# A change to a kernel

A Trainium2 kernel in raw Bass. Each change is traced through the code before it is run; then its result is given, and at the end why.

## The inputs

From the reference program:

~~~python
kernel_name = 'mk_metaformer_d1_conv_nchw96_r2_35d614'
~~~

The reference program's inputs, by name, type and shape:

~~~text
x: float32 [4, 48, 128, 128]
L0_conv_w_pc: float32 [12, 12, 3, 3]
L0_conv_w_in: float32 [254, 48, 1, 1]
L0_conv_fft_w: float32 [254, 1, 1, 8, 5]
L0_conv_w_out: float32 [48, 127, 1, 1]
L0_ffn_W1: float32 [192, 48]
L0_ffn_b1: float32 [192]
L0_ffn_W2: float32 [48, 192]
L0_ffn_b2: float32 [48]
~~~

## The kernel

This version passes the check below. Parts that the changes do not touch are left out, as marked.

~~~python
from contextlib import ExitStack
import numpy as np
import concourse.bass as bass
from concourse import mybir
F32 = mybir.dt.float32
F16 = mybir.dt.float16
F8 = mybir.dt.float8e5
ALU = mybir.AluOpType
ACT = mybir.ActivationFunctionType
AX_X = mybir.AxisListType.X
BATCH, CH, H, W = 4, 48, 128, 128
CC = CH // 4
HID2 = 2 * int(CH * 2.66)
HID = HID2 // 2
FF = 4 * CH
PATCH = 8
NF = PATCH * PATCH
# ... lines 18 to 23 left out
HALF = 64
SPAN = HALF + CH
XSPAN = 2 * CH
TSPAN = SPAN + 1
PW = W + 2
PR = H + 2
PLANE = BATCH * PR * PW
SROW = 2 * PATCH
CG = SROW // 2
# ... lines 33 to 36 left out
KSPAN = HALF + KC
KP = 2 * 3 * CC
def transform_constants():
# ... lines 40 to 65 left out
    return f32(fwd.reshape(PX, 2 * NF)), f32(inv.reshape(2 * NF, PX)), f32(sel), np.eye(128, dtype=np.float32)
def metaformer_kernel(nc, x, w_pc, w_in, fft_w, w_out, w1, b1, w2, b2, fwd_d, inv_d, sel_d, eye_d, out):
    with ExitStack() as ctx:
        def sb(name, shape, dt=F32):
            return ctx.enter_context(nc.sbuf_tensor(name, shape, dt))
        def sem(name):
            return ctx.enter_context(nc.semaphore(name))
        eye = sb("eye", [128, 128])
# ... lines 74 to 80 left out
        raw_w2 = sb("raw_w2", [CH, FF])
        raw_pc = sb("raw_pc", [KP, 3, CC])
        raw_b = sb("raw_b", [128, 3])
        b8 = sb("b8", [128, 3], F8)
        bq = sb("bq", [128, 3])
        win32 = sb("win32", [KC, HID2])
        win = sb("win", [128, 2, HID2], F16)
        wt32 = sb("wt32", [40, HID2])
        freq_w = sb("freq_w", [2 * NF, 2, HID2])
        wout = sb("wout", [HID, HALF])
        pc32 = sb("pc32", [KP, 3, CC])
        wpc = sb("wpc", [KP, 3, 32], F16)
        l1 = sb("l1", [128, 3, 128], F8)
        l1h = sb("l1h", [128, 3, 128], F16)
        eye8 = sb("eye8", [128, 128], F8)
        l2 = sb("l2", [128, 3, 128], F8)
# ... lines 97 to 109 left out
        cx = sb("cx", [CC * CG, 2, 2 * W])
        crm = sb("crm", [CC * CG, 2, 2, 2 * W])
        cz = sb("cz", [CC * CG, 2 * W])
        cz16 = sb("cz16", [CC * CG, 2, 2, 2, PW], F16)
        taps = sb("taps", [KP, SROW * PW], F16)
# ... lines 115 to 131 left out
        bank = [ctx.enter_context(nc.psum_tensor(f"misc{i}", [128, 512], F32)) for i in range(4)]
        mixp = [ctx.enter_context(nc.psum_tensor(f"mixp{i}", [128, 512], F32)) for i in range(2)]
        inva = ctx.enter_context(nc.psum_tensor("inva", [128, 512], F32))
        invb = ctx.enter_context(nc.psum_tensor("invb", [128, 512], F32))
        rm_d = nc.dram_tensor("rm_scratch", [2, 2, SROW, W], F32).ap()
        cz_d = nc.dram_tensor("cz_scratch", [2, CC, BATCH * PR, PW], F16).ap()
        eye_in = sem("eye_in")
        const_in = sem("const_in")
        bias_in = sem("bias_in")
# ... lines 141 to 147 left out
        cz_out = [sem(f"cz_out{p}") for p in range(2)]
        col_in = sem("col_in")
        out_stored = sem("out_stored")
        wT = sem("wT")
# ... lines 152 to 163 left out
        xord_ready = sem("xord_ready")
# ... lines 165 to 169 left out
        rmT_ready = sem("rmT_ready")
        tpix_ready = sem("tpix_ready")
        q16_ready = sem("q16_ready")
        hid16_ready = sem("hid16_ready")
        hid8_ready = sem("hid8_ready")
        y16_ready = sem("y16_ready")
        row_zeroed = sem("row_zeroed")
        small_set = sem("small_set")
        zeroed = sem("zeroed")
# ... lines 179 to 184 stand in the diff
        mr_ready = sem("mr_ready")
        lo_ready = sem("lo_ready")
        gmix_ready = sem("gmix_ready")
        h_ready = sem("h_ready")
        tch_ready = sem("tch_ready")
        mean2 = sem("mean2")
        stat2 = sem("stat2")
        qpix_ready = sem("qpix_ready")
        relu_ready = sem("relu_ready")
# ... lines 194 to 202 left out
        cz_ready = sem("cz_ready")
# ... lines 204 to 212 left out
        def upto(count, most=None):
            if not isinstance(count, int):
                return count
            return max(count if most is None else min(count, most), 0)
        FIRST, LAST = 8, STEPS - 8
        DRAIN = STEPS + 3
        OLDER, OLD, NEW = STEPS - 3, STEPS - 2, STEPS - 1
        UNROLL = 8
        def live(t, behind):
            u, c = t
            return (not isinstance(u, int)) or 0 <= c - behind < STEPS
        def at(t, behind):
            u, c = t
            return c - behind if isinstance(u, int) else UNROLL * u + (c - behind)
        def nth(t, behind):
            u, c = t
            return (c - behind) // 2 if isinstance(u, int) else UNROLL // 2 * u + (c - behind) // 2
        def ring(t, behind, size=2):
            return (t[1] - behind) % size
        def run(eng, step, setup=None, first=None):
# ... lines 233 to 238 left out
            for t in range(LAST, DRAIN):
                step((0, t))
        def image(n):
            return n // SPI
        halves = lambda t: t.rearrange("p i (j c) -> p (i j) c", j=2)
        channels = lambda b: b[:].rearrange("p (i c) -> p i c", c=HALF)[:, :, 0:CH]
        tiles = lambda t: t.rearrange("p (r i w) -> p i r w", r=PATCH, w=TW)
        by_step = lambda d: d.rearrange("b c (s j r) w -> b s j c (r w)", s=SPI, j=2)
        xv, ov = by_step(x), by_step(out)
# ... lines 248 to 253 stand in the diff
                n = at(t, behind)
                for j in range(2):
                    sp.dma_start(xin[CH * j:CH * j + CH, ring(t, behind), :],
                                 xv[image(n), n % SPI, j]).then_inc(x_in[ring(t, behind)], 16)
            def load_cx(t, behind):
                n = at(t, behind)
                sp.dma_start(cx[:, ring(t, behind)], x_rows[image(n), n % SPI, 0:CC])\
                  .then_inc(cx_in[ring(t, behind)], 16)
            def load_res(t, behind):
                n = at(t, behind)
                for j in range(2):
                    sp.dma_start(xres[HALF * j:HALF * j + CH, ring(t, behind), :],
                                 xv[image(n), n % SPI, j]).then_inc(xres_in[ring(t, behind)], 16)
            sp.dma_start(eye[:], eye_d).then_inc(eye_in, 16)
            load_x((0, 0), 0)
            load_cx((0, 0), 0)
            load_x((0, 0), -1)
# ... lines 271 to 275 left out
            sp.dma_start(raw_out[:], w_out.rearrange("o c a b -> o (c a b)")).then_inc(const_in, 16)
            sp.dma_start(raw_w1[:], w1.rearrange("(g p) c -> p g c", g=2)).then_inc(const_in, 16)
            sp.dma_start(raw_w2[:], w2).then_inc(const_in, 16)
            for dst, src in ((sel, sel_d), (fwd, fwd_d), (inv, inv_d)):
                sp.dma_start(dst[:], src).then_inc(const_in, 16)
            def setup():
                sp.wait_ge(zeroed, 1)
                with nc.allow_non_contiguous_dma(reason="small weights, once"):
                    for part in range(2):
# ... lines 285 to 290 stand in the diff
                sp.wait_ge(rm_in[ring(t, 0)], upto(32 * nth(t, 0)))
                sp.sem_inc(sp_held, 1)
                for kind in range(2):
                    for j in range(2):
                        q = (kind * 2 + j) * PAIRS
                        dst = rm_d[ring(t, 0), kind, j * PATCH:(j + 1) * PATCH]
                        sp.dma_start(dst.rearrange("r (i w) -> i r w", w=TW),
                                     rm_t[q:q + PAIRS, :].rearrange("i (r w) -> i r w", w=TW))\
                          .then_inc(rm_out, 16)
            def rows_in(t):
                a = at(t, 0)
                if isinstance(a, int) and a == 1:
                    sp.wait_ge(rm_out1, 64)
                else:
                    sp.wait_ge(rm_out, upto(64 * max(a, 1)))
                sp.wait_ge(csub, upto(a - 1))
                sp.sem_inc(sp_held, 1)
                for kind in range(2):
                    src = rm_d[ring(t, 0), kind].rearrange("(g q) w -> g (q w)", g=CG)
                    sp.dma_start(crm[:, ring(t, 0), kind, :], src.unsqueeze(0).to_broadcast([CC, CG, 2 * W]))\
                      .then_inc(rm_in[ring(t, 0)], 16)
# ... lines 312 to 318 stand in the diff
                if live(t, 3):
                    sp.wait_ge(tch_ready, upto(2 * (n - 1)))
                    sp.sem_inc(sp_held, 1)
                    load_res(t, 3)
# ... lines 323 to 328 stand in the diff
                    load_cx(t, 0)
                if early:
                    rows_in(t)
# ... lines 332 to 342 stand in the diff
                        sp.wait_ge(pads_out, 16 * 4)
                    for ahead in range(2):
                        sp.wait_ge(cz_out[ring(t, 2 - ahead)], upto(32 * (nth(t, 2 - ahead) + 1), 16 * STEPS))
                    sp.sem_inc(sp_held, 1)
                    sp.wait_ge(stream_done, upto(c))
                    sp.sem_inc(sp_held, 1)
                    src = bass.AP(cz_d.tensor, rows16(c) * PW, [[PLANE, 2 * CC], [PW, 3], [1, SROW * PW]])
                    sp.dma_start(taps[:], src).then_inc(col_in, 16)
                if live(t, 6):
                    sp.wait_ge(out_ready, upto(l + 1))
                    sp.sem_inc(sp_held, 1)
                    for j in range(2):
                        sp.dma_start(ov[image(l), l % SPI, j], ob[HALF * j:HALF * j + CH, :])\
                          .then_inc(out_stored, 16)
# ... lines 357 to 362 stand in the diff
                for j in range(2):
                    sp.dma_start(ov[image(l), l % SPI, j], done[HALF * j:HALF * j + CH, :]).then_inc(out_stored, 16)
            sp.wait_ge(out_stored, 32 * (STEPS + 1))
            for p in range(2):
                sp.wait_ge(cz_out[p], 16 * STEPS)
            sp.wait_ge(rm_out, 64 * (STEPS - 1))
            sp.wait_ge(rm_out1, 64)
        @block.tensor
        def _(pe):
            def setup():
                pe.wait_ge(const_in, 16 * (9 + 6))
                for g in range(2):
                    pe.transpose(inva[0:KC, g * HID:(g + 1) * HID], raw_in[:, g, :], eye[0:HID, 0:HID])
                    pe.transpose(inva[0:40, HID2 + g * HID:HID2 + (g + 1) * HID], raw_fft[:, g, :], eye[0:HID, 0:HID])
                pe.transpose(invb[0:HID, 0:CH], raw_out[:], eye[0:CH, 0:CH])
                for g in range(2):
                    pe.transpose(invb[0:CH, 64 + g * 96:64 + (g + 1) * 96], raw_w1[:, g, :], eye[0:96, 0:96])
                pe.transpose(mixp[0][0:128, 0:CH], raw_w2[:, 0:128], eye[0:CH, 0:CH])
                pe.transpose(mixp[0][0:64, 64:64 + CH], raw_w2[:, 128:FF], eye[0:CH, 0:CH]).then_inc(wT, 1)
                pe.wait_ge(wT_out, 1)
                pe.matmul(mixp[1][:, 0:HID2], sel[:], wt32[:], start=True, stop=True).then_inc(wT, 1)
            def mix(t, s):
                n = at(t, 3)
                if isinstance(t[0], int) and n == 0:
# ... lines 387 to 391 left out
                pair = bank if s == 1 else mixp
                for e in range(2):
                    for zpart, wpart in ((zh, 0), (zl, 0), (zh, 1), (zl, 1)):
                        for q in range(2):
                            r0 = HALF * q
                            mm = pe.matmul(pair[q][:, e * HID2:(e + 1) * HID2],
# ... lines 398 to 402 left out
            def inverse(t, behind, s, between=None):
# ... lines 404 to 413 left out
                for q in range(4):
                    mm = pe.matmul(invb[0:HID, q * PX:(q + 1) * PX], gmix[:, s % 2, q, HID:HID2], inv[:],
                                   start=True, stop=True, skip_group_check=True)
                mm.then_inc(inv_done, 1)
            def project(t, half, dst):
                m = at(t, 4)
                pe.wait_ge(h_ready, upto(4 * m + 2 * half + 2))
                for j in range(2):
                    mm = pe.matmul(dst[HALF * j:HALF * j + HALF, :], wout[:], hbuf[:, half, j, :, :],
                                   start=True, stop=True, skip_group_check=True)
                mm.then_inc(proj_done, 1)
            def stream(t):
                a, c, n, m = (at(t, d) for d in (0, 2, 3, 4))
                if isinstance(t[0], int) and c == 0:
                    pe.wait_ge(set_done, 1)
# ... lines 429 to 432 left out
                if live(t, 0) and not (isinstance(t[0], int) and a == 0):
# ... lines 434 to 438 left out
                        w0 = 2 * TW * g + dx
                        src = rows[:, :, w0:w0 + 2 * TW].rearrange("p r (i w) -> p i r w", w=TW)
                        mm = pe.matmul(bank[3][32 * g:32 * g + 32, :], wpc[:, dx, :], src,
                                       start=(dx == 0), stop=(dx == 2), skip_group_check=True)
                mm.then_inc(stream_done, 1)
            def convolve(t):
                c = at(t, 2)
                pe.wait_ge(convs_ready, upto(c + 1))
# ... lines 447 to 456 stand in the diff
                pe.wait_ge(mr_ready, upto(a + 1))
                pe.wait_ge(mr_half, upto(a + 1))
                if isinstance(t[0], int):
                    pe.wait_ge(lo_ready, upto(2 * n + 2))
                pe.wait_ge(rmT_ready, upto(a))
                pe.wait_ge(tsq_ready, upto(2 * m + 2))
                pe.transpose(bank[3][0:32, 0:128], rm[:].rearrange("p a j i -> p (a j i)"), eye[:])\
                  .then_inc(rmT_done, 1)
            def hidden(t, c, g, dst):
                r0, r1 = ((0, CH), (HALF, SPAN), (0, SPAN))[g]
                pe.matmul(dst[:], l1h[r0:r1, g, :], q16[r0:r1, 4 * c:4 * c + 4, :], start=True, stop=True,
                          skip_group_check=True).then_inc(hid_done, 1)
            def second_layer(t):
                n, l = at(t, 3), at(t, 6)
                pair = mixp
# ... lines 472 to 474 left out
                for c in range(2):
                    for g in range(2):
                        r0 = HALF * g
                        pe.matmul(pair[c][r0:r0 + HALF, :], l2[:, g, r0:r0 + HALF], hid8[:, 3 * c + g, :],
                                  start=True, stop=False, skip_group_check=True)
                for c in range(2):
# ... lines 481 to 483 left out
                    for r0 in (0, HALF):
                        mm = pe.matmul(pair[c][r0:r0 + HALF, :], l2[:, 2, r0:r0 + HALF], hid8[:, 3 * c + 2, :],
                                       start=False, stop=True, skip_group_check=True)
                    mm.then_inc(y_done, 1)
            def turn_tokens(t):
                a, n, k, l = (at(t, d) for d in (0, 3, 5, 6))
                peeled = not FIRST <= t[1] < LAST
                pe.wait_ge(qpix_ready, upto(k + 1))
                pe.wait_ge(gmix_ready, upto(8 * n + 4, 8 * STEPS))
                if peeled:
# ... lines 494 to 500 left out
            def turn_rest(t):
                m = at(t, 4)
                pe.wait_ge(tch_ready, upto(2 * m + 2))
                for i in range(PAIRS):
                    mm = pe.transpose(bank[2 + i // 4][:, (i % 4) * 128:(i % 4) * 128 + TSPAN],
                                      tch[0:TSPAN, ring(t, 4, 4), i, :], eye[0:TSPAN, 0:TSPAN])
                    if i % 4 == 3:
                        mm.then_inc(tT_done, 1)
            def drain():
                def project_half(half, dst):
                    for j in range(2):
                        mm = pe.matmul(dst[HALF * j:HALF * j + HALF, :], wout[:], hbuf[:, half, j, :, :],
                                       start=True, stop=True, skip_group_check=True)
                    mm.then_inc(proj_done, 1)
                def turn_rest_half(half, dst):
                    pe.wait_ge(tch_ready, 2 * NEW + half + 1)
                    for i in range(4):
                        mm = pe.transpose(dst[:, i * 128:i * 128 + TSPAN], tch[0:TSPAN, NEW % 4, 4 * half + i, :],
                                          eye[0:TSPAN, 0:TSPAN])
                    mm.then_inc(tT_done, 1)
                def turn_tokens_half(half, dst):
                    for i in range(4):
                        mm = pe.matmul(dst[:, i * PX:(i + 1) * PX], qpix[:, 4 * half + i, :], eye8[:],
                                       start=True, stop=True, skip_group_check=True)
                    mm.then_inc(qT_done, 1)
                def first_layer(k, c, dst):
                    pe.wait_ge(q16_ready, 2 * k + c + 1)
                    for g in range(3):
                        hidden(t, c, g, dst[g])
                def second_layer_half(c, dst):
                    for g in range(2):
                        r0 = HALF * g
                        pe.matmul(dst[r0:r0 + HALF, :], l2[:, g, r0:r0 + HALF], hid8[:, 3 * c + g, :],
                                  start=True, stop=False, skip_group_check=True)
                    for r0 in (0, HALF):
                        mm = pe.matmul(dst[r0:r0 + HALF, :], l2[:, 2, r0:r0 + HALF], hid8[:, 3 * c + 2, :],
# ... lines 537 to 542 left out
                def between():
                    pe.wait_ge(hid8_ready, 6 * OLDER + 3)
                    second_layer_half(0, mixp[0])
# ... lines 546 to 552 left out
                project_half(1, mixp[1])
                pe.wait_ge(hid8_ready, 6 * OLD)
                pe.wait_ge(y16_ready, 2 * OLDER + 1)
                second_layer_half(1, mixp[0])
                pe.wait_ge(tpix_ready, 2 * NEW + 1)
                pe.wait_ge(tsq_ready, 2 * NEW + 1)
                first_layer(OLD, 0, (bank[0], bank[2], invb))
# ... lines 560 to 562 left out
                first_layer(OLD, 1, (bank[1], inva, mixp[1]))
# ... lines 564 to 570 left out
                first_layer(NEW, 0, (bank[2], invb, bank[3]))
# ... lines 572 to 574 left out
                second_layer_half(0, mixp[0])
# ... lines 576 to 579 left out
                first_layer(NEW, 1, (bank[0], mixp[1], bank[1]))
# ... lines 581 to 591 left out
                second_layer_half(1, invb)
            def step(t):
                a, n, m, k, l = (at(t, d) for d in (0, 3, 4, 5, 6))
                peeled = not FIRST <= t[1] < LAST
                if peeled:
# ... lines 597 to 606 left out
                if live(t, 0):
                    if not peeled:
                        pe.wait_ge(hid16_ready, upto(6 * l + 5))
                    if peeled and a == 0:
                        pe.wait_ge(eye_in, 16)
                    pe.wait_ge(xord_ready, upto(a + 1))
                    for i in range(PAIRS):
                        mm = pe.transpose(bank[i // 4][:, (i % 4) * 128:(i % 4) * 128 + XSPAN],
                                          xord[:, i * PX:(i + 1) * PX], eye[0:XSPAN, 0:XSPAN])
                        if i % 4 == 3:
                            mm.then_inc(xT_done, 1)
                    if peeled and a == 1:
                        rows(t, 1)
                if live(t, 3):
                    if not peeled:
                        pe.wait_ge(rmT_ready, upto(a))
                    pe.wait_ge(conv_read, upto(n + 1))
                    pe.wait_ge(zpix_ready, upto(n + 1))
                    for i in range(PAIRS):
                        if i == 4:
                            pe.wait_ge(xsq_ready, upto(2 * a + 1, 2 * STEPS))
                        mm = pe.matmul(bank[(3, 0)[i // 4]][0:KSPAN, (i % 4) * PX:(i % 4 + 1) * PX],
                                       zpix[:, ring(t, 3), i, 0:KSPAN], fwd[:], start=True, stop=True,
                                       skip_group_check=True)
                        if i % 4 == 3:
                            mm.then_inc(coef_done, 1)
# ... lines 633 to 640 stand in the diff
                    mix(t, 1)
                if live(t, 4):
                    pe.wait_ge(lo_ready, upto(2 * n + 1, 2 * STEPS))
                    project(t, 0, bank[3])
                    pe.wait_ge(hid16_ready, upto(6 * l + 6))
                    project(t, 1, bank[2])
                if live(t, 6):
                    second_layer(t)
                if live(t, 3):
                    inverse(t, 3, 0)
                if live(t, 5):
                    turn_tokens(t)
                if live(t, 4):
                    turn_rest(t)
                if live(t, 3):
                    pe.wait_ge(y16_ready, upto(2 * l + 2))
# ... lines 657 to 662 stand in the diff
                    hidden(t, 0, 2, bank[2])
                turn = live(t, 0) and not (peeled and a == 0)
                if live(t, 3):
# ... lines 666 to 675 stand in the diff
                        keep_busy(2)
                if live(t, 3):
                    mix(t, 3)
                if live(t, 5):
                    pe.wait_ge(hid16_ready, upto(6 * k + 2))
                    hidden(t, 1, 0, bank[0])
                    hidden(t, 1, 1, bank[1])
                    pe.wait_ge(hid16_ready, upto(6 * k + 3))
                    hidden(t, 1, 2, bank[2])
                if live(t, 2):
                    convolve(t)
                    if peeled and a == 2:
                        keep_busy(3)
# ... lines 689 to 693 left out
        def _(act):
# ... lines 695 to 699 left out
            def accumulators(t, c, groups):
                k = at(t, 5)
                for g in groups:
                    act.wait_ge(hid_done, upto(6 * k + 3 * c + g + 1))
                    act.wait_ge(hid8_ready, upto(6 * (k - 1) + 3 * c + g + 1))
                    act.activation(hid16[:, 3 * c + g, :], bank[g][:], ACT.Copy).then_inc(hid16_ready, 1)
            def activations(k, c, groups):
                for g in groups:
# ... lines 708 to 711 left out
                    act.activation(hid8[:, 3 * c + g, :], hid16[:, 3 * c + g, :], ACT.Copy, saturate=False)\
                       .then_inc(hid8_ready, 1)
            def rows(t, behind):
                a = at(t, behind)
                second = isinstance(a, int) and a == 1
# ... lines 717 to 719 left out
                act.activation((rm_t1 if second else rm_t)[:], bank[3][0:32, 0:128], ACT.Copy).then_inc(rmT_ready, 1)
            def rows_out(t, behind):
                a = at(t, behind)
                act.wait_ge(rmT_ready, upto(a + 1))
                rows_of, sent = (rm_t1, rm_out1) if a == 1 else (rm_t, rm_out)
                for kind in range(2):
                    for j in range(2):
                        q = (kind * 2 + j) * PAIRS
                        dst = rm_d[ring(t, behind), kind, j * PATCH:(j + 1) * PATCH]
# ... lines 729 to 743 stand in the diff
                act.wait_ge(xT_done, upto(2 * a))
                act.activation(xord[:].rearrange("p (i r w) -> p i r w", r=PATCH, w=TW),
                                tiles(xin[:, ring(t, behind), :]), ACT.Copy).then_inc(xord_ready, 1)
            act.wait_ge(row_zeroed, 1)
            for part in range(2):
                for r in (0, PR - 1):
                    images = cz_d[part].rearrange("c (b r) w -> c b r w", b=BATCH)
                    act.dma_start(images[:, :, r, :], zero_row[0:CC, :].unsqueeze(1).to_broadcast([CC, BATCH, PW]))\
                      .then_inc(pads_out, 16)
            order_x((0, 0), 0)
            def tokens(t):
                k = at(t, 5)
                for q in range(2):
                    act.wait_ge(qT_done, upto(2 * k + q + 1))
                    act.wait_ge(hid_done, upto(6 * k))
                    act.activation(q16[:, 4 * q:4 * q + 4, :].rearrange("p i c -> p (i c)"),
                                   bank[q][0:SPAN, :], ACT.Copy)\
                       .then_inc(q16_ready, 1)
            def rest(t):
                m = at(t, 4)
                for q in range(2):
# ... lines 765 to 769 left out
                    act.activation(tpix[:, 4 * q:4 * q + 4, 0:TSPAN], src, ACT.Copy).then_inc(tpix_ready, 1)
# ... lines 771 to 774 left out
            def sums(t, halves_of):
                l = at(t, 6)
                pair = mixp
                act.wait_ge(out_ready, upto(l))
                for q in halves_of:
                    act.wait_ge(y_done, upto(2 * l + q + 1))
                    act.activation(y16[:, 4 * q:4 * q + 4, :].rearrange("p i c -> p (i c)"),
                                   pair[q][0:SPAN, :], ACT.Copy).then_inc(y16_ready, 1)
            def drain():
                def convert(k, c, g, tile=None):
                    act.wait_ge(relu_ready, 6 * k + 3 * c + g + 1)
                    act.wait_ge(y_done, 2 * (k - 1) + c + 1)
                    act.activation(hid8[:, 3 * c + g, :], hid16[:, 3 * c + g, :], ACT.Copy, saturate=False)\
                       .then_inc(hid8_ready, 1)
                def rest_half(half, src):
# ... lines 790 to 794 left out
                    act.activation(tpix[:, 4 * half:4 * half + 4, 0:TSPAN],
                                   src[:].rearrange("p (i c) -> p i c", c=128)[:, :, 0:TSPAN],
                                   ACT.Copy).then_inc(tpix_ready, 1)
                    act.activation(tsq[:, 8 * half:8 * half + 8, :], channels(src), ACT.Square).then_inc(tsq_ready, 1)
                def tokens_half(k, half, src):
                    act.wait_ge(qT_done, 2 * k + half + 1)
                    act.wait_ge(hid_done, 6 * (k - 1) + 3 * half + 3)
                    act.activation(q16[:, 4 * half:4 * half + 4, :].rearrange("p i c -> p (i c)"),
                                   src[0:SPAN, :], ACT.Copy).then_inc(q16_ready, 1)
                def accumulate(k, c, g, src, converted):
                    act.wait_ge(hid_done, 6 * k + 3 * c + g + 1)
                    act.wait_ge(hid8_ready, converted)
                    act.activation(hid16[:, 3 * c + g, :], src[:], ACT.Copy).then_inc(hid16_ready, 1)
                def sum_half(l, c, src, dst):
                    act.wait_ge(y_done, 2 * l + c + 1)
                    act.activation(dst[0:SPAN, 4 * c:4 * c + 4, :].rearrange("p i c -> p (i c)"),
                                   src[0:SPAN, :], ACT.Copy).then_inc(y16_ready, 1)
# ... lines 812 to 818 left out
                sum_half(OLDER, 0, mixp[0], y16)
# ... lines 820 to 822 left out
                sum_half(OLDER, 1, mixp[0], y16)
# ... lines 824 to 832 left out
                accumulate(NEW, 0, 1, invb, 6 * OLD + 2)
# ... lines 834 to 837 left out
                sum_half(OLD, 0, mixp[0], y16)
                convert(NEW, 0, 0)
                accumulate(NEW, 1, 0, bank[0], 6 * OLD + 3)
                accumulate(NEW, 1, 1, mixp[1], 6 * OLD + 4)
# ... lines 842 to 845 left out
                sum_half(NEW, 1, invb, zh)
                for half in range(2):
                    act.wait_ge(late_out, half + 1)
                    c0 = HALF * half
                    for j in range(2):
                        act.dma_start(ov[image(NEW), NEW % SPI, j].rearrange("c (r w) -> c r w", w=W)[:, :, c0:c0 + HALF],
                                      xres[HALF * j:HALF * j + CH, 0, :].rearrange("c (r w) -> c r w", w=W)[:, :, c0:c0 + HALF])\
                           .then_inc(out_stored, 16)
            def step(t):
                a, n, m, k, l = (at(t, d) for d in (0, 3, 4, 5, 6))
                filling = isinstance(t[0], int) and t[1] < 3
                if live(t, 0):
                    for q in range(2):
                        act.wait_ge(xT_done, upto(2 * a + q + 1))
                        if q == 0:
                            act.wait_ge(xcen_ready, upto(a - 1))
                            act.wait_ge(sum1, upto(a - 1))
                        src = bank[q][:].rearrange("p (i c) -> p i c", c=128)[:, :, 0:XSPAN]
                        act.activation(xpix[:, ring(t, 0), 4 * q:4 * q + 4, :], src, ACT.Copy).then_inc(xpix_ready, 1)
# ... lines 865 to 870 stand in the diff
                        act.wait_ge(coef_done, upto(2 * n + q + 1))
                        act.activation(zh[0:KSPAN, 4 * q:4 * q + 4, :].rearrange("p i c -> p (i c)"),
                                       bank[(3, 0)[q]][0:KSPAN, :], ACT.Copy).then_inc(hi_ready, 1)
                if live(t, 4):
                    gelu(t, 4, 3)
                if live(t, 6):
                    activations(l, 0, range(3))
                    activations(l, 1, range(3))
                if live(t, 6):
                    sums(t, range(2))
                if filling and t[1] == 1:
                    rows(t, 1)
# ... lines 883 to 889 stand in the diff
                    order_x(t, -1)
                if live(t, 3):
                    gelu(t, 3, 0)
                if live(t, 5):
                    tokens(t)
                if live(t, 4):
                    rest(t)
                if live(t, 5):
                    accumulators(t, 0, (0,))
                if live(t, 0) and not filling:
# ... lines 900 to 904 left out
                if live(t, 2):
                    c = at(t, 2)
                    act.wait_ge(stream_done, upto(c + 1))
                    act.activation(convs[:].rearrange("p u x -> p (u x)"), bank[3][:], ACT.Copy)\
# ... lines 909 to 911 left out
                if live(t, 2):
                    act.wait_ge(conv_done, upto(c + 1))
                    dst = halves(zpix[:, ring(t, 2)])[:, :, 0:2 * CC].rearrange("p (g u) c -> p g u c", u=4)
                    src = bank[3][:].rearrange("p (u g c) -> p g u c", u=4, g=4)[:, :, :, 0:2 * CC]
                    act.activation(dst, src, ACT.Copy, scale=1.0 / SCALE).then_inc(conv_read, 1)
                if live(t, 3):
                    gelu(t, 3, 2)
            def setup():
                act.wait_ge(zeroed, 1)
# ... lines 921 to 923 left out
        def _(dve):
            dve.memset(zero_row[:], 0.0).then_inc(row_zeroed, 1)
            dve.memset(neg_half[:], -0.5).then_inc(set_dve, 1)
            dve.memset(rm[:], 0.0).then_inc(set_dve, 1)
            dve.wait_ge(set_dve, 2)
            dve.sem_inc(small_set, 1)
            for tile in (raw_b, cz16, xres, zpix, qpix, win, wout, l1, l2, wpc):
                dve.memset(tile[:], 0.0).then_inc(set_dve, 1)
            dve.wait_ge(set_dve, 12)
            dve.sem_inc(zeroed, 1)
            def setup():
                dve.wait_ge(wT, 1)
                dve.tensor_copy(wt32[:], inva[0:40, HID2:2 * HID2]).then_inc(wT_out, 1)
                dve.tensor_scalar(win32[:], inva[0:KC, 0:HID2], SCALE, None, ALU.mult).then_inc(set_dve, 1)
# ... lines 938 to 973 stand in the diff
                dve.wait_ge(rm_in[1], 32)
                dve.wait_ge(cz_ready, 1)
                dve.tensor_tensor(cz[:], cx[:, 1], crm[:, 1, 0], ALU.mult).then_inc(cmul, 1)
                dve.wait_ge(cmul, 2)
                dve.tensor_tensor(cz[:], cz[:], crm[:, 1, 1], ALU.subtract).then_inc(csub, 1)
                dve.wait_ge(csub, 2)
                dve.tensor_copy(cz16[:, 1, 0, :, 1:1 + W], czr).then_inc(chi, 1)
                dve.wait_ge(chi, 2)
                dve.tensor_tensor(cz16[:, 1, 1, :, 1:1 + W], czr, cz16[:, 1, 0, :, 1:1 + W],
                                  ALU.subtract).then_inc(cz_ready, 1)
# ... lines 984 to 990 left out
            def weigh(t, s):
                n = at(t, 3)
                pair = bank if s == 1 else mixp
                dve.wait_ge(inv_done, upto(8 * n + 2 * s - 2))
                for q in range(2):
                    dve.wait_ge(mix_done, upto(8 * n + 2 * s + q + 1))
                    dve.tensor_tensor(gmix[:, s % 2, 2 * q:2 * q + 2, 0:HID2],
                                      pair[q][:, 0:2 * HID2].rearrange("p (e c) -> p e c", e=2),
                                      freq_w[:], ALU.mult).then_inc(gmix_ready, 1)
            def gate(t, behind, s):
# ... lines 1001 to 1005 left out
                dve.tensor_tensor(hbuf[:, s // 2, :, 2 * e:2 * e + 2, :],
                                  gact[:, s % 2].rearrange("p (j i c) -> p j i c", j=2, i=2),
                                  invb[0:HID, :].rearrange("p (j i c) -> p j i c", j=2, i=2),
                                  ALU.mult).then_inc(h_ready, 1)
            def residual(t, half):
# ... lines 1011 to 1015 left out
                dst = tch[:, ring(t, 4, 4), 4 * half:4 * half + 4, :].rearrange("p i x -> p (i x)")
                dve.tensor_tensor(split(dst), split(bank[(3, 2)[half]][:]),
# ... lines 1018 to 1032 left out
            def scale_tokens(t):
# ... lines 1034 to 1039 left out
                dve.tensor_tensor(halves(qpix)[:, :, 0:CH], tcen[:], rstd, ALU.mult, saturate=False)\
# ... lines 1041 to 1062 left out
            def drain():
                t = (0, DRAIN)
                def residual_half(half, src):
# ... lines 1066 to 1069 left out
                    dst = tch[:, NEW % 4, 4 * half:4 * half + 4, :].rearrange("p i x -> p (i x)")
                    dve.tensor_tensor(split(dst), split(src[:]),
                                      tiles(xres[:, NEW % 2, :])[:, 4 * half:4 * half + 4],
                                      ALU.add).then_inc(tch_ready, 1)
                def norm_half(half):
# ... lines 1075 to 1085 left out
                    if half == 0:
                        residual_half(1, mixp[1])
# ... lines 1088 to 1092 left out
                def scale_half(half):
# ... lines 1094 to 1099 left out
                    dve.tensor_tensor(halves(qpix)[:, o:o + 8, 0:CH], tcen[:, o:o + 8, :], rstd, ALU.mult,
                                      saturate=False).then_inc(qpix_ready, 1)
                def accumulate(k, c, src, sem_of, count):
                    dve.wait_ge(hid_done, 6 * k + 3 * c + 3)
                    dve.wait_ge(sem_of, count)
                    dve.tensor_copy(hid16[:, 3 * c + 2, :], src[:]).then_inc(late_hid16, 1)
                def relu_part(k, c, part):
                    if part == 0:
# ... lines 1108 to 1110 left out
                    g, size = ((0, 2), (2, 1))[part]
                    buf = hid16[:, 3 * c + g:3 * c + g + size, :]
                    dve.tensor_scalar(buf, buf, bq[:, part:part + 1], 0.0, ALU.add, ALU.max).then_inc(relu_ready, size)
                def convert(k, c, g):
                    dve.wait_ge(relu_ready, 6 * k + 3 * c + g + 1)
                    dve.wait_ge(y_done, 2 * (k - 1) + c + 1)
                    dve.tensor_copy(hid8[:, 3 * c + g, :], hid16[:, 3 * c + g, :], saturate=False).then_inc(late_hid8, 1)
                def bias_half(l, c, buf):
                    dve.wait_ge(y16_ready, 2 * l + c + 1)
                    part = buf[0:SPAN, 4 * c:4 * c + 4, :]
                    dve.tensor_scalar(part, part, bq[0:SPAN, 2:3], None, ALU.add).then_inc(yb_ready, 1)
# ... lines 1122 to 1132 left out
                accumulate(OLD, 0, invb, hid8_ready, 6 * OLDER + 3)
# ... lines 1134 to 1139 left out
                accumulate(OLD, 1, mixp[1], hid8_ready, 6 * OLDER + 6)
# ... lines 1141 to 1160 left out
            def step(t):
# ... lines 1162 to 1165 left out
                    dve.wait_ge(pow1, upto(a - 7))
                    dve.wait_ge(zpix_ready, upto(a - 7))
                    dve.wait_ge(xpix_ready, upto(2 * a + 2))
                    dve.tensor_reduce(st1[:, 0, :], halves(xpix[:, ring(t, 0)])[:, :, 0:CH], AX_X, ALU.add).then_inc(sum1, 1)
                if live(t, 3):
                    low_parts(t, 0)
                    low_parts(t, 1)
                if live(t, 0):
                    dve.wait_ge(sum1, upto(a + 1))
# ... lines 1175 to 1180 stand in the diff
                if live(t, 0):
                    dve.wait_ge(xsq_ready, upto(2 * a + 2))
                    dve.tensor_reduce(st1[:, 1, :], xsq[:], AX_X, ALU.add).then_inc(stat1, 1)
                    dve.wait_ge(mean1, upto(a + 1))
                    dve.scalar_tensor_tensor(out=st1[:, 3, :], in0=st1[:, 2, :], scalar=-1.0, in1=st1[:, 2, :],
                                             op0=ALU.mult, op1=ALU.mult).then_inc(stat1, 1)
                    dve.wait_ge(stat1, upto(4 * a + 2))
                    dve.scalar_tensor_tensor(out=st1[:, 4, :], in0=st1[:, 1, :], scalar=1.0 / CH, in1=st1[:, 3, :],
                                             op0=ALU.mult, op1=ALU.add).then_inc(stat1, 1)
                if live(t, 0):
                    dve.wait_ge(stat1, upto(4 * a + 3))
# ... lines 1192 to 1197 stand in the diff
                    weigh(t, 1)
                if live(t, 5):
                    scale_tokens(t)
                if live(t, 4):
                    residual(t, 0)
                    residual(t, 1)
                if live(t, 0) and not (isinstance(a, int) and a == 0):
                    rows(t, 0)
                if live(t, 6):
# ... lines 1207 to 1211 left out
                if live(t, 4):
                    second_norm(t)
                if live(t, 5):
                    relu(t, 0)
                if live(t, 3):
                    gate(t, 3, 1)
                if live(t, 3):
                    weigh(t, 3)
                if live(t, 5):
# ... lines 1221 to 1226 stand in the diff
        def _(pool):
            def convolved_channels(t):
                z = at(t, 1)
                czr = cz[:].rearrange("p (q w) -> p q w", w=W)
                pool.wait_ge(cx_in[ring(t, 1)], upto(16 * (nth(t, 1) + 1)))
                pool.wait_ge(rm_in[ring(t, 1)], upto(32 * (nth(t, 1) + 1)))
                pool.wait_ge(cz_ready, upto(z))
                pool.tensor_tensor(cz[:], cx[:, ring(t, 1)], crm[:, ring(t, 1), 0], ALU.mult).then_inc(cmul, 1)
                pool.wait_ge(cmul, upto(z + 1))
                pool.tensor_tensor(cz[:], cz[:], crm[:, ring(t, 1), 1], ALU.subtract).then_inc(csub, 1)
                pool.wait_ge(csub, upto(z + 1))
                pool.wait_ge(cz_out[ring(t, 1)], upto(32 * nth(t, 1)))
                pool.sem_inc(pool_held, 1)
                pool.tensor_copy(cz16[:, ring(t, 1), 0, :, 1:1 + W], czr).then_inc(chi, 1)
                pool.wait_ge(chi, upto(z + 1))
                pool.tensor_tensor(cz16[:, ring(t, 1), 1, :, 1:1 + W], czr, cz16[:, ring(t, 1), 0, :, 1:1 + W],
                                   ALU.subtract).then_inc(cz_ready, 1)
# ... lines 1244 to 1258 left out
            def step(t):
                a, n, m, k, l = (at(t, d) for d in (0, 3, 4, 5, 6))
                filling = isinstance(t[0], int) and t[1] < 2
                if not filling and live(t, 1) and not (isinstance(a, int) and a == 2):
# ... lines 1263 to 1273 left out
                if filling and a == 1:
                    centre(t, 1)
                if live(t, 0) and not (filling and a == 0):
# ... lines 1277 to 1285 left out
                if filling and live(t, 1):
# ... lines 1287 to 1298 left out
            def drain():
# ... lines 1300 to 1311 left out
                def output_half(l, c, dst):
                    pool.wait_ge(yb_ready, OLDER + 2 * (l - OLDER) + c + 1)
                    pool.tensor_tensor(tiles(dst)[:, 4 * c:4 * c + 4],
# ... lines 1315 to 1328 left out
            def setup():
                pool.wait_ge(zeroed, 1)
# ... lines 1331 to 1350 left out
~~~

## The check

Each version is built for the chip and then run in the instruction-level simulator with its race detector on. The run must end, and the outputs must be finite and agree with the reference within bounds. A version can fail by a data race, a semaphore race, a deadlock, NaN or inf, wrong values, a read of memory that it has not written, or a refusal by the build. The simulator fills memory that was never written with NaN and refuses most reads of bytes that still belong to an earlier tile.

## Change 1, to the kernel above

~~~diff
--- before.py
+++ after.py
@@ -179,6 +179,7 @@
         set_dve = sem("set_dve")
         wT_out = sem("wT_out")
         set_done = sem("set_done")
+        set_act = sem("set_act")
         sum1 = sem("sum1")
         mean1 = sem("mean1")
         stat1 = sem("stat1")
@@ -248,6 +249,11 @@
         x_rows = x.rearrange("b c (s g q) w -> b s c g (q w)", s=SPI, g=CG)
         def rows16(n):
             return n * SROW + image(n) * 2
+        def store_channels(eng, t, part):
+            dst = cz_d[part, :, bass.ds(rows16(at(t, 1)) + 1, SROW), :]
+            eng.dma_start(dst.rearrange("c (g q) w -> c g (q w)", g=CG),
+                          cz16[:, ring(t, 1), part].rearrange("p q w -> p (q w)"))\
+               .then_inc(cz_out[ring(t, 1)], 16)
         @block.sync
         def _(sp):
             def load_x(t, behind):
@@ -285,6 +291,14 @@
                         for dx in range(3):
                             sp.dma_start(raw_pc[part * 3 * CC:(part + 1) * 3 * CC, dx, :],
                                          w_pc[:, :, :, dx].rearrange("o i dy -> (i dy) o")).then_inc(const_in, 16)
+            def biases():
+                with nc.allow_non_contiguous_dma(reason="small weights, once"):
+                    sp.dma_start(raw_b[:, 0:1], b1[0:128].rearrange("(p o) -> p o", o=1)).then_inc(bias_in, 16)
+                    for j in range(2):
+                        sp.dma_start(raw_b[HALF * j:HALF * j + HALF, 1:2],
+                                      b1[128:FF].rearrange("(p o) -> p o", o=1)).then_inc(bias_in, 16)
+                        sp.dma_start(raw_b[HALF * j:HALF * j + CH, 2:3],
+                                      b2.rearrange("(p o) -> p o", o=1)).then_inc(bias_in, 16)
             def rows_out(t):
                 a = at(t, 0)
                 sp.wait_ge(rmT_ready, upto(a + 1))
@@ -312,7 +326,7 @@
             def step(t):
                 a, n, m, k, l = (at(t, d) for d in (0, 3, 4, 5, 6))
                 early = isinstance(t[0], int) and t[1] < 2
-                if live(t, -1) and not (isinstance(t[0], int) and t[1] == 0):
+                if live(t, -1) and not early:
                     sp.wait_ge(xord_ready, upto(a))
                     sp.sem_inc(sp_held, 1)
                     load_x(t, -1)
@@ -323,6 +337,8 @@
                 if early:
                     if a == 0:
                         setup()
+                        sp.wait_ge(xord_ready, 1)
+                        load_x(t, -2)
                 if live(t, 0) and not early:
                     sp.wait_ge(cmul, upto(a - 1))
                     sp.sem_inc(sp_held, 1)
@@ -332,11 +348,8 @@
                 if live(t, 1):
                     sp.wait_ge(cz_ready, upto(a))
                     sp.sem_inc(sp_held, 1)
-                    for part in range(2):
-                        dst = cz_d[part, :, bass.ds(rows16(at(t, 1)) + 1, SROW), :]
-                        sp.dma_start(dst.rearrange("c (g q) w -> c g (q w)", g=CG),
-                                     cz16[:, ring(t, 1), part].rearrange("p q w -> p (q w)"))\
-                          .then_inc(cz_out[ring(t, 1)], 16)
+                    for part in range(2 if not (isinstance(a, int) and a == 2) else 1):
+                        store_channels(sp, t, part)
                 if live(t, 2):
                     c = at(t, 2)
                     if isinstance(c, int) and c == 0:
@@ -357,6 +370,8 @@
                 if live(t, 0) and not early:
                     rows_out(t)
                     rows_in(t)
+                if isinstance(a, int) and a == 2:
+                    biases()
             run(sp, step)
             for l, done in ((OLDER, ob[:]), (OLD, xres[:, 1, :])):
                 sp.wait_ge(out_ready, OLDER + 2 * (l - OLDER) + 2)
@@ -447,10 +462,9 @@
                 for u in range(4):
                     mm = pe.transpose(bank[3][:, u * 128:(u + 1) * 128], convs[:, u, :], eye[:])
                 mm.then_inc(conv_done, 1)
-            def keep_busy(count, dst=mixp[0]):
-                pe.wait_ge(set_done, 1)
+            def keep_busy(count):
                 for i in range(count):
-                    pe.matmul(dst[:, (i % 4) * 128:(i % 4 + 1) * 128], eye[:], eye[:], start=True, stop=True,
+                    pe.matmul(bank[2][:, (i % 4) * 128:(i % 4 + 1) * 128], eye[:], eye[:], start=True, stop=True,
                               skip_group_check=True)
             def rows(t, behind):
                 a, n, m = (at(t, d) for d in (behind, 3, 4))
@@ -633,8 +647,10 @@
                 if live(t, 4):
                     inverse(t, 4, 3)
                 if peeled and a == 3:
-                    keep_busy(6, bank[2])
-                if live(t, 3):
+                    keep_busy(6)
+                if live(t, 3):
+                    if peeled and a == 3:
+                        pe.wait_ge(set_act, 10)
                     mix(t, 0)
                     pe.wait_ge(lo_ready, upto(2 * n + 2, 2 * STEPS))
                     pe.wait_ge(xsq_ready, upto(2 * a + 2, 2 * STEPS))
@@ -657,6 +673,8 @@
                     mix(t, 2)
                 if live(t, 5):
                     pe.wait_ge(q16_ready, upto(2 * k + 2))
+                    if peeled and a == 5:
+                        pe.wait_ge(set_done, 2)
                     hidden(t, 0, 0, bank[0])
                     hidden(t, 0, 1, bank[1])
                     pe.wait_ge(tsq_ready, upto(2 * m + 1, 2 * STEPS))
@@ -666,10 +684,10 @@
                     inverse(t, 3, 1, (lambda: rows(t, 0)) if turn else None)
                 elif turn:
                     if a == 2:
-                        keep_busy(20)
+                        keep_busy(24)
                     rows(t, 0)
                     if a == 2:
-                        keep_busy(8)
+                        keep_busy(10)
                 if live(t, 2):
                     stream(t)
                     if peeled and a == 2:
@@ -729,15 +747,18 @@
                         act.dma_start(dst.rearrange("r (i w) -> i r w", w=TW),
                                       rows_of[q:q + PAIRS, :].rearrange("i (r w) -> i r w", w=TW))\
                            .then_inc(sent, 16)
-            def biases():
-                act.wait_ge(zeroed, 1)
-                with nc.allow_non_contiguous_dma(reason="small weights, once"):
-                    act.dma_start(raw_b[:, 0:1], b1[0:128].rearrange("(p o) -> p o", o=1)).then_inc(bias_in, 16)
-                    for j in range(2):
-                        act.dma_start(raw_b[HALF * j:HALF * j + HALF, 1:2],
-                                      b1[128:FF].rearrange("(p o) -> p o", o=1)).then_inc(bias_in, 16)
-                        act.dma_start(raw_b[HALF * j:HALF * j + CH, 2:3],
-                                      b2.rearrange("(p o) -> p o", o=1)).then_inc(bias_in, 16)
+            def layers():
+                act.wait_ge(wT, 1)
+                for j in range(2):
+                    p0 = HALF * j
+                    for dst, part in ((l1[p0:p0 + CH, j, :], invb[0:CH, 64:64 + 128]),
+                                      (l1[p0:p0 + CH, 2, p0:p0 + HALF], invb[0:CH, 64 + 128:64 + FF]),
+                                      (l2[:, j, p0:p0 + CH], mixp[0][:, 0:CH]),
+                                      (l2[p0:p0 + HALF, 2, p0:p0 + CH], mixp[0][0:HALF, 64:64 + CH])):
+                        act.activation(dst, part, ACT.Copy, saturate=False).then_inc(set_act, 1)
+                act.wait_ge(wT, 2)
+                for e in range(2):
+                    act.activation(freq_w[:, e, :], mixp[1][:, 0:HID2], ACT.Copy).then_inc(set_act, 1)
             def order_x(t, behind):
                 a = at(t, behind)
                 act.wait_ge(x_in[ring(t, behind)], upto(32 * (nth(t, behind) + 1)))
@@ -865,6 +886,10 @@
                         act.wait_ge(stat1, upto(4 * a))
                         act.sem_inc(act_held, 1)
                         act.activation(xsq[:, 8 * q:8 * q + 8, :].rearrange("p (i j) c -> p i (j c)", j=2), src, ACT.Square).then_inc(xsq_ready, 1)
+                if filling and t[1] == 2:
+                    layers()
+                    act.wait_ge(cz_ready, 2)
+                    store_channels(act, t, 1)
                 if live(t, 3):
                     act.wait_ge(mix_done, upto(8 * n))
                     for q in range(2):
@@ -883,7 +908,6 @@
                     rows_out(t, 1)
                     rows(t, 0)
                     rows_out(t, 0)
-                    biases()
                 if filling and t[1] > 1:
                     rows(t, 0)
                 if live(t, -1):
@@ -938,36 +962,26 @@
                 dve.tensor_scalar(pc32[:], raw_pc[:], SCALE, None, ALU.mult).then_inc(set_dve, 1)
                 dve.tensor_copy(wout[:, 0:CH], invb[0:HID, 0:CH]).then_inc(set_dve, 1)
                 dve.tensor_reduce(wout[:, CH:CH + 1], invb[0:HID, 0:CH], AX_X, ALU.add).then_inc(set_dve, 1)
-                for j in range(2):
-                    p0 = HALF * j
-                    dve.tensor_copy(l1[p0:p0 + CH, j, :], invb[0:CH, 64:64 + 128], saturate=False).then_inc(set_dve, 1)
-                    dve.tensor_copy(l1[p0:p0 + CH, 2, p0:p0 + HALF], invb[0:CH, 64 + 128:64 + FF], saturate=False)\
-                       .then_inc(set_dve, 1)
-                    dve.tensor_copy(l2[:, j, p0:p0 + CH], mixp[0][:, 0:CH], saturate=False).then_inc(set_dve, 1)
-                    dve.tensor_copy(l2[p0:p0 + HALF, 2, p0:p0 + CH], mixp[0][0:HALF, 64:64 + CH], saturate=False)\
-                       .then_inc(set_dve, 1)
-                dve.wait_ge(wT, 2)
-                for e in range(2):
-                    dve.tensor_copy(freq_w[:, e, :], mixp[1][:, 0:HID2]).then_inc(set_dve, 1)
-                dve.wait_ge(set_dve, 12 + 14)
-                dve.tensor_copy(l1h[:], l1[:]).then_inc(set_dve, 1)
                 dve.wait_ge(eye_in, 16)
                 dve.tensor_copy(eye8[:], eye[:], saturate=False).then_inc(set_dve, 1)
+                dve.wait_ge(set_dve, 12 + 5)
                 for base in (0, HALF):
                     dve.tensor_copy(win[base:base + KC, 0, :], win32[:]).then_inc(set_dve, 1)
                 dve.tensor_copy(wpc[:, :, 0:CC], pc32[:]).then_inc(set_dve, 1)
-                dve.wait_ge(set_dve, 12 + 19)
+                dve.wait_ge(set_dve, 12 + 8)
                 dve.tensor_tensor(win[0:KC, 1, :], win32[:], win[0:KC, 0, :], ALU.subtract).then_inc(set_dve, 1)
                 dve.tensor_tensor(wpc[:, :, CC:2 * CC], pc32[:], wpc[:, :, 0:CC], ALU.subtract).then_inc(set_dve, 1)
-                dve.wait_ge(set_dve, 12 + 21)
+                dve.wait_ge(set_dve, 12 + 10)
                 dve.tensor_copy(win[HALF:HALF + KC, 1, :], win[0:KC, 1, :]).then_inc(set_done, 1)
                 dve.wait_ge(set_done, 1)
-                second_channels()
+            def late_setup():
                 dve.wait_ge(bias_in, 16 * 5)
                 dve.tensor_copy(b8[:], raw_b[:], saturate=False).then_inc(set_dve, 1)
-                dve.wait_ge(set_dve, 12 + 22)
+                dve.wait_ge(set_dve, 12 + 11)
                 dve.tensor_copy(bq[:], b8[:]).then_inc(set_dve, 1)
-                dve.wait_ge(set_dve, 12 + 23)
+                dve.wait_ge(set_act, 10)
+                dve.tensor_copy(l1h[:], l1[:]).then_inc(set_done, 1)
+                dve.wait_ge(set_dve, 12 + 12)
             def second_channels():
                 czr = cz[:].rearrange("p (q w) -> p q w", w=W)
                 dve.wait_ge(cx_in[1], 16)
@@ -1175,6 +1189,7 @@
                     dve.tensor_scalar(st1[:, 2, :], st1[:, 0, :], 1.0 / CH, None, ALU.mult).then_inc(mean1, 1)
                 first_mix = isinstance(a, int) and a == 3
                 if first_mix:
+                    dve.wait_ge(set_act, 10)
                     weigh(t, 0)
                 if live(t, 4):
                     gate(t, 4, 3)
@@ -1192,6 +1207,8 @@
                     dve.tensor_scalar(st1[:, 5, :], st1[:, 4, :], 1e-6, None, ALU.add).then_inc(stat1, 1)
                 if isinstance(a, int) and a == 1:
                     rows(t, 1)
+                if isinstance(a, int) and a == 2:
+                    second_channels()
                 if live(t, 3) and not first_mix:
                     weigh(t, 0)
                 if live(t, 3):
@@ -1221,6 +1238,8 @@
                     relu(t, 1)
                 if live(t, 3):
                     gate(t, 3, 2)
+                if isinstance(a, int) and a == 4:
+                    late_setup()
             run(dve, step, setup, 2)
             drain()
         @block.gpsimd
~~~

### Trace

**Step 1. The hunks.**
- New semaphore `set_act`.
- `store_channels(eng, t, part)`: the cz16-to-`cz_d` store as a helper, incrementing `cz_out[ring]` by 16.
- `biases()` moves from ACT to SP and loses its own `zeroed` wait; it fills `raw_b`, `bias_in`.
- SP no longer loads x at step 1; step 0 loads x(2) after `xord_ready` 1.
- SP stores only part 0 at a == 2; ACT stores part 1.
- SP calls `biases()` at the end of step 2.
- `keep_busy` loses its `set_done` wait and its `mixp[0]` default; it targets `bank[2]`.
- PE waits `set_act` 10 before the first `mix(t, 0)`, and `set_done` 2 before the first `hidden`. Filler counts become 24 and 10.
- ACT gains `layers()`: l1, l2, freq_w from `invb`, `mixp[0]`, `mixp[1]`.
- DVE setup loses those copies and is renumbered; `late_setup` holds b8, bq, l1h; `second_channels` moves into step 2.

**Step 2. x loads.** Could x(2) overwrite x(0) early? At step 0, `load_x(t, -2)` gives n = 2, ring 0. `xord_ready` 1 is raised by `order_x((0, 0), 0)`, which reads `xin` ring 0 after `x_in[0]` reached 32. The removed step-1 load used `upto(a)` = 1, the same threshold. Step 2 loads n = 3 into ring 1 after `xord_ready` 2. Each index is loaded once. The increments for n = 2 start after the wait for 32 was met, so that wait cannot be filled by them. ACT's first `order_x` needs only `row_zeroed` and x(0), so SP's new wait ends.

**Step 3. DVE counts.** Before setup, `set_dve` is 2 + 10 = 12. Setup adds win32, pc32, wout copy, wout reduce, eye8: 17, matching `12 + 5`. Two win copies and wpc give 20, matching `12 + 8`. Two subtractions give 22, matching `12 + 10`. The HALF copy raises `set_done` to 1. Late: b8 makes 23 (`12 + 11`), bq makes 24 (`12 + 12`). b8 to bq is a same-engine read after write, which needs a semaphore according to the Trainium skill's VectorE page; the wait for 23 gives it. The wait for 24 covers bq before `relu` at step 5.

**Step 4. `layers()` counts and operands.** Two trips of four copies plus two freq_w copies make 10, so every `set_act` wait of 10 needs all of them. ACT may read PSUM, and fp8 goes to SBUF, not PSUM. Starts 0 and 64 are used as in the removed copies. Destinations l1[0:48,0], l1[64:112,1], the two l1 slices at index 2 and the l2 slices are disjoint. The `saturate=False` form on ACT already occurs for hid8.

Is the zero fill of l1 and l2 ordered before ACT? `zeroed` follows all memsets, SP waits it before the six raw_pc loads, PE waits all 15 `const_in` loads, then raises `wT`. ACT waits `wT` 1. The chain closes without a direct wait.

**Step 5. Readers of l1, l2, freq_w, l1h.** `weigh(t, 0)` at a == 3 has `dve.wait_ge(set_act, 10)`. PE reads l2 first at step 6, after its own `set_act` wait at step 3. l1h is copied at DVE step 4 after `set_act` 10 and raises `set_done` to 2; PE waits that at a == 5 before `hidden(t, 0, 0, ...)`. `set_done` 2 comes after 1 was awaited on DVE, so earlier waits for 1 are not ambiguous.

**Step 6. PSUM reuse.** Could PE overwrite sources while ACT reads? `mix(t, 0)` writes `mixp`, after `set_act` 10; `inverse` writes `inva` and `invb` later in PE order. DVE's reads of `inva` and `invb` precede `set_done` 1, because of the `set_dve` 17 wait, and `stream` at c == 0 waits it at step 2. `sel` writes `mixp[1]` while ACT may read `mixp[0]`: different banks.

`bank[2]` under `keep_busy`: at steps 2 and 3 the printed transposes of x use banks 0 and 1, coefficients 3 and 0. The printed uses of bank 2 begin with `project(t, 1, bank[2])` at step 4, on PE itself. `eye` was awaited at a == 0. Dropping the wait exposes no reader there.

**Step 7. ACT against DVE on `invb`.** DVE's `wout` copy and reduce read `invb[0:HID, 0:CH]`; ACT reads `invb[0:CH, 64:256]`. Both need only `wT` 1. ACT also waits `stat1` 8 and x(2) transposes, none of which is printed as following the wout copy. So two engines can read one bank and quadrant with no order. The Trainium skill's PSUM page counts reads against reads as a collision on silicon. No bytes conflict here, both are reads of disjoint columns. Whether the simulator's detector flags a read pair is not shown by the code. This remains open as the main risk.

**Step 8. Split store.** At step 2, z = 1, ring 1. SP and ACT each wait `cz_ready` 2, which DVE raises after its last subtraction in `second_channels`. `cz_out[1]` gets 16 from each. The taps wait asks 32, so it needs both. The store of z = 3 follows `cz_ready` 4, and Pool's write for z = 3 first waits `cz_out[1]` at 32, so no later increment can fill that count. Final total `16 * STEPS` per ring is unchanged.

**Step 9. Does ACT at step 2 close a cycle?** ACT: xpix, xsq, `layers`, `cz_ready` 2, store, then rows. DVE: setup needs `wT` 1 from PE setup; `wT` 2 needs `wT_out`, the first DVE copy. DVE step 2 needs `xsq_ready` 6, which ACT gives before `layers`. `second_channels` needs `rm_in[1]` 32, issued by SP at step 1 after `rm_out1` 64 from ACT step 1, and `cz_ready` 1 from Pool. DVE's rows for a = 2 come afterwards; PE's `rows(t, 0)` waits those, and ACT's rows wait PE after the store. PE `stream` needs taps, SP taps need both stores, neither of which needs `stream`. No cycle appears. Where setup sits inside `run` is left out, but DVE's first = 2 is unchanged.

**Step 10. Moved second channels and biases.** DVE writes cz and cz16 ring 1 after `cz_ready` 1; Pool skips a == 2 and for z = 2 waits `cz_ready` 2. `biases()` runs after SP's `zeroed` wait at step 0, raises 5 × 16, and `late_setup` waits 80. SP reaches its end of step 2 without needing DVE step 4. The hidden bias reader at live(t, 6) is two steps later; its lines are left out.

**Step 11. Weighing.** Counts, readers, bank reuse and the split store all close. The riskiest new access is ACT's reading of `invb` and `mixp` before PE reuses them, closed by `pe.wait_ge(set_act, 10)`. The one residue is the unordered read pair on `invb`, which alters no bytes and would matter only if the detector counts reads against reads. The forecast is a pass, with a PSUM conflict as the alternative.

Verdict before the run: it passes the check (chance of passing: 77 in 100).

### Result

The version failed with a data race.

~~~text
PsumBankConflict: PSUM bank conflict (core 0): Activation READ(invb) and the earlier DVE READ(invb) both use PSUM bank 7, partitions 0-31, and nothing orders them: the earlier instruction is DVE instruction #32 and engine Activation is only synchronized with DVE instructions through #28.
Prior Instruction I-11597 : DVE TensorReduce out=[dt.float32@wout_set+48:[[64, 127], [1, 1]]] in=[dt.float32@invb_set:[[512, 127], [1, 48]]] op=AluOpType.add axis=AxisListType.X  update:S[set_dve]++1
Current Instruction I-8432 : ACT Activation wait:S[wT]>=1 out=[dt.float8e5@l1_set:[[384, 48], [1, 128]]] in=[dt.float32@invb_set+64:[[512, 48], [1, 128]], 0, 1, 0] func=ActivationFunctionType.Copy  update:S[set_act]++1
~~~

## Trying a fix

Step 7 found it: bank 7 is `invb`. DVE #32, the `wout` reduce over columns 0 to 47, and ACT's first l1 copy from column 64 follow only `wT` 1; ACT knows DVE through #28. `layers()` needs a wait covering that reduce's `set_dve` increment.

~~~diff
--- before.py
+++ after.py
@@ -750,4 +750,5 @@
             def layers():
                 act.wait_ge(wT, 1)
+                act.wait_ge(set_dve, 12 + 5)
                 for j in range(2):
                     p0 = HALF * j
~~~

`set_dve` 17 counts the `wout` copy, the reduce and eye8, so both DVE reads of `invb` end before ACT's. Later `set_dve` increments follow DVE's own wait for 17. `layers()` already needed `wT_out` from the same DVE setup, whose copies up to eye8 need nothing from ACT step 2, so no cycle appears. The `mixp` reads stay on ACT alone. Left-out readers of bq or freq_w remain the risk. Chance of passing: 86 in 100.

The patched version passed the check.

The pass bears out the `invb` pair as the fault, and the patched version was not run on a chip. The wait cures it and keeps every line of the change. It gives up any overlap of `layers()` with DVE setup through eye8. By the count, a wait for `12 + 4` would already take in both `invb` reads, with eye8 as the one copy more. No run tested the other hunks alone. The readers of `bq` and `freq_w` named as a risk are partly left out.

## Why change 1 failed

The deciding rule is in the Trainium skill's PSUM page: two different engines must not use one bank and 32-partition quadrant at once, reads against reads and disjoint columns included. Before the change, one DVE queue held all these reads, so no second engine met them.

A chip would be exposed too if the reads overlap: the page reports an error status and wrong data for reader pairs. That was not run here.

The trace in hindsight. Step 7 found the exact pair and said that nothing printed orders it. It then lowered the finding with "No bytes conflict here, both are reads of disjoint columns" and left it open on how the detector treats reads. Bytes do not decide a bank conflict, and the page that the step itself cited counts reads against reads. Step 11 repeated the error with "alters no bytes" and forecast a pass, although the page says colliding readers mostly get wrong data.

Step 6 ordered the DVE reads only against PE's reuse of `invb`, not against the new ACT reader.

Step 10 named a bias reader at `live(t, 6)`, two steps later. A likely reader comes sooner: the call `relu(t, 0)`, whose body is left out, stands under `live(t, 5)`, one step after `late_setup`. Step 3 had this right, and the wait for `12 + 12` covers it.

The recounted values 17, 20, 22, 24 and 10 hold, and the patched version relies on the first of them.

To carry over. When PSUM reads move from one engine to another, list every read and write by any other engine in the same bank and 32-partition quadrant, those left on the old engine first, and find the wait or chain of waits that orders each against the new reader. Disjoint columns, or both accesses being reads, do not excuse a missing order.
